# A change to a kernel

A Trainium2 kernel in raw Bass. Each change is traced through the code before it is run; then its result is given, and at the end why.

## The inputs

From the reference program:

~~~python
kernel_name = 'mk_adj_preln_d4_adj_256_60f615'
~~~

The reference program's inputs, by name, type and shape:

~~~text
x: float32 [3327, 256]
adj: float32 [3327, 3327]
L0_gnn_neigh_W: float32 [256, 256]
L0_gnn_lin_W: float32 [256, 512]
L1_gnn_W_proj: float32 [256, 256]
L1_gnn_b_proj: float32 [256]
L1_gnn_W_gcn: float32 [256, 256]
L1_gnn_b_gcn: float32 [256]
L2_gnn_W1: float32 [256, 32]
L2_gnn_W2: float32 [32, 256, 256]
L2_gnn_b: float32 [32, 256]
L3_gnn_W1: float32 [256, 256]
L3_gnn_b1: float32 [256]
L3_gnn_W2: float32 [256, 256]
L3_gnn_b2: float32 [256]
L3_gnn_W3: float32 [256, 256]
L3_gnn_b3: float32 [256]
L3_gnn_g1: float32 [256]
L3_gnn_be1: float32 [256]
L3_gnn_g2: float32 [256]
L3_gnn_be2: float32 [256]
L3_gnn_g3: float32 [256]
L3_gnn_be3: float32 [256]
~~~

## The kernel

This version passes the check below. Parts that the changes do not touch are left out, as marked.

~~~python
from contextlib import ExitStack
import concourse.bass as bass
from concourse import mybir
F32 = mybir.dt.float32
F32R = mybir.dt.float32r
BF16 = mybir.dt.bfloat16
I32 = mybir.dt.int32
ALU = mybir.AluOpType
ACT = mybir.ActivationFunctionType
AX = mybir.AxisListType
P = 128
N = 3327
T = (N + P - 1) // P
# ... lines 14 to 16 left out
HB = T // 2
# ... lines 18 to 23 left out
LAYER0, LAYER1, LAYER2, LAYER3A, LAYER3B, LAYER3C = range(6)
# ... lines 25 to 29 left out
class Tile:
# ... lines 31 to 33 left out
    def next(self):
        return Tile(self.u, 1) if self.s == 0 else Tile(self.u + 1, 0)
    def prev(self):
        return Tile(self.u, 0) if self.s == 1 else Tile(self.u - 1, 1)
    def before(self, t):
        return not isinstance(self.t, int) or self.t < t
LAST = Tile(T // 2 - 1, 1)
def tiles(eng, step, tail=2, pairs=1, before_tail=None):
# ... lines 42 to 49 left out
    for t in range(T - tail, T):
        step(Tile(t // 2, t % 2) if t < T - 1 else LAST)
def beyond(value):
    return not isinstance(value, int) or value > 0
def column(buf, t):
    return buf[:, t:t + 1] if isinstance(t, int) else buf[:, bass.ds(t, 1)]
def build(nc, x, adjn, adjb, adjf, neigh_w, lin_wt, w_proj, b_proj, w_gcn, b_gcn, e_w1, e_w2, e_b, w1, b1, w2, b2, w3, b3,
          g1, be1, g2, be2, g3, be3, out):
    with ExitStack() as ctx:
# ... lines 59 to 71 left out
        half = HB * P
# ... lines 73 to 147 left out
        bank = [ctx.enter_context(nc.psum_tensor(f"bank{i}", [P, 512], F32)) for i in range(8)]
# ... lines 149 to 184 left out
        proj_done, tanh_done, h2hi_ready, h2lo_ready = (
            sem("proj_done"), sem("tanh_done"), sem("h2hi_ready"), sem("h2lo_ready"))
        dense_done, dense_kept = sem("dense_done"), sem("dense_kept")
# ... lines 188 to 198 left out
        DENSE = (LAYER0, LAYER1, LAYER2, LAYER3A, LAYER3B)
# ... lines 200 to 210 left out
        def cross_of(p, s):
            return pcross[s][:, 0:F] if p == LAYER0 else pacc[s][:, F:2 * F]
# ... lines 213 to 221 left out
        def weight(w, k=None):
            return WONE[:, :, :] if k is None else W[:, :, k * F:(k + 1) * F], w.rearrange("(a p) f -> p a f", p=P)
        def spread(buf, v):
            return buf[:, :], v.rearrange("(a f) -> a f", a=1).to_broadcast([P, F])
        loads_of = {
            LAYER0: [weight(w_proj, 0), weight(w_gcn, 1)],
# ... lines 228 to 236 left out
        def _(sp):
# ... lines 238 to 243 left out
            def load_all(p, source, first=0):
                with sp.Fori(first, T // 2) as u:
# ... lines 246 to 253 left out
            load(LAYER0, Tile(0, 0), adjb)
# ... lines 255 to 258 left out
            load(LAYER0, Tile(0, 1), adjb)
            load_all(LAYER0, adjb, 1)
# ... lines 261 to 291 left out
        def _(pool):
# ... lines 293 to 318 left out
            for p in ALL:
# ... lines 320 to 328 left out
                def norm(k):
                    n = T * p + k.t
                    if p == LAYER0 and k is LAST:
# ... lines 332 to 341 left out
                    if beyond(n):
# ... lines 343 to 354 left out
        def _(act):
# ... lines 356 to 362 left out
            def squashed(p, k, q):
                if p == LAYER1:
                    raw = raw_of(p, k, q)
                    act.wait_ge(sq_ready, 2 * k.t + q + 1)
                    nc.scalar.activation(raw, raw, ACT.Tanh).then_inc(th_ready, 1)
            def hi(p, k, q):
                n = 2 * T * p + 2 * k.t + q
                if p == LAYER1:
                    act.wait_ge(th_ready, 2 * k.t + q + 1)
                else:
                    act.wait_ge(raw_in[2 * k.s + q], raw_landed(p, k))
                act.wait_ge(hi_used, n + 1)
                act.wait_ge(lo_ready, n + 3)
                nc.scalar.activation(HI[:, q, :], raw_of(p, k, q), ACT.Copy).then_inc(hi_ready, 1)
            def cross(p, k):
                n = T * p + k.t
                act.wait_ge(lo_used, PRIME + 2 * (n + 1))
                if beyond(n):
                    act.wait_ge(sum_ready, n)
                nc.scalar.activation(CROSS[:, :], cross_of(p, k.s), ACT.Copy).then_inc(cross_ready, 1)
            def row(p, k):
                n = T * p + k.t
                if p < LAYER3A:
                    act.wait_ge(nmr_done, n + 1)
                    if beyond(n):
                        act.wait_ge(rt_done, n)
                    nc.scalar.activation(ROW[:, :], X[:, k.t, :], ACT.Relu, bias=NMR[:, 0:1],
                                         scale=RSTD[:, 0:1]).then_inc(row_ready, 1)
                elif p < LAYER3C:
                    act.wait_ge(row_ready, n + 1)
                    nc.scalar.activation(R[:, k.t, :], ROW[:, :], ACT.Copy).then_inc(row_kept, 1)
            def turned(p, k):
                n = T * p + k.t
                if p == LAYER3C:
                    return
                act.wait_ge(rt_done, n + 1)
                if beyond(n):
                    act.wait_ge(dense_done, n)
                if p == LAYER1 and beyond(k.t):
                    act.wait_ge(ht_kept, k.t)
                nc.scalar.activation(HTHI[:, :], pt[:, 0:F], ACT.Copy).then_inc(hthi_ready, 1)
            def dense_1(p, k):
# ... lines 405 to 410 stand in the diff
                    act.wait_ge(tanh_done, 2 * k.t + 2)
                    if beyond(k.t):
                        act.wait_ge(dense_done, k.t)
                    nc.scalar.activation(H2HI[:, :], H2[:, :], ACT.Copy).then_inc(h2hi_ready, 1)
                if p == LAYER1:
                    act.wait_ge(dense_done, n + 1)
                    nc.scalar.activation(NODE[:, k.t, :], pd[:, 0:K], ACT.Copy).then_inc(dense_kept, 1)
                if p == LAYER3C:
                    act.wait_ge(out_ready, k.t + 1)
                    act.dma_start(out[k.t], X[:, k.t, :]).then_inc(out_done, 16)
            def dense_2(p, k):
                if p == LAYER0:
                    act.wait_ge(dense_done, k.t + 1)
                    nc.scalar.activation(HN[:, k.t, :], pd[:, F:2 * F], ACT.Copy).then_inc(dense_kept, 1)
            def cut_h(p, j):
                act.wait_ge(lo_used, PRIME + 2 * T * p - (j < HB))
                src = cut_source(p)
                if p == LAYER2:
                    act.wait_ge(ein_added, EIN_PRIME + 2 * T * (E_GROUPS - 1) + min(2 * j + 3, 2 * T))
                    act.wait_ge(ein_done, EIN_PRIME + T * E_GROUPS)
                else:
                    act.wait_ge(dense_kept, T * (p - 1) + j + 1)
                if p in L3:
                    nc.scalar.activation(hi_of(j), src[:, j, :], ACT.Copy, scale=DINV[:, j:j + 1]).then_inc(split_hi, 1)
                else:
                    nc.scalar.activation(hi_of(j), src[:, j, :], ACT.Copy).then_inc(split_hi, 1)
            def cut_some(p, j0, j1):
                for j in range(j0, j1):
                    cut_h(p, j)
            def params(p):
                if p == LAYER0:
                    act.wait_ge(dense0_done, T)
                    act.wait_ge(w_lo, 1)
                else:
                    act.wait_ge(row_ready, T * p)
                    act.wait_ge(dense_done, past(p, DENSE))
                    act.wait_ge(dense_kept, past(p, DENSE))
                for dst, src in loads_of[p]:
                    act.dma_start(dst, src).then_inc(par_in, 16)
            def weights_hi(p):
                if p not in (LAYER1, LAYER3C):
                    act.wait_ge(par_in, par_count(p))
                    whole, high = (W, WHI) if p == LAYER0 else (WONE, WONE_CUT[0])
# ... lines 454 to 460 left out
            def row0(k):
                act.wait_ge(nmr0_done, k.t + 1)
                if beyond(k.t - 1):
# ... lines 464 to 466 left out
            def turned0(k):
                act.wait_ge(rt0_done, k.t + 1)
                if beyond(k.t - 1):
# ... lines 470 to 474 left out
            def step0(k):
                if k.before(T - 1):
                    turned0(k.next())
                if beyond(k.t):
                    keep0(k.prev())
                if k.before(T - 3):
                    row0(k.next().next().next())
            first = Tile(0, 0)
            row0(first)
            row0(first.next())
            turned0(first)
            row0(first.next().next())
            tiles(act, step0, TAIL, 2, lambda: hi(LAYER0, first, 0))
            keep0(LAST)
            hi(LAYER0, first, 1)
            act.wait_ge(const_in, 48)
            nc.scalar.activation(ENHI[:, :, :], EN[:, :, :], ACT.Copy).then_inc(w_hi, 1)
            params(LAYER0)
            weights_hi(LAYER0)
            def general():
                act.wait_ge(flag_done, 1)
                flag = act.value_load(FLAG[0:1, 0:1], min_val=0, max_val=1)
                with act.If(flag):
                    with act.Fori(0, T) as t:
                        act.wait_ge(fsq_done, t + 1)
                        nc.scalar.activation(FVAL[:, :], FTMP[:, :], ACT.Tanh).then_inc(fval_done, 1)
                        for b in range(FBLOCKS):
                            w = min(4 * P, NP - 4 * P * b)
                            act.wait_ge(fturned, FBLOCKS * t + b + 1)
                            nc.scalar.activation(FTMP[:, 4 * P * b:4 * P * b + w], pturn[b % 2][:, 0:w],
                                                 ACT.Copy).then_inc(fout_ready, 1)
                act.wait_ge(flag_done, 1)
            for p in ALL:
                if p == LAYER2:
                    act.wait_ge(ht_kept, T)
                    act.wait_ge(lo_used, PRIME + 2 * T * p)
                    def cut_e(g, s):
                        act.wait_ge(ew_in[s], 16 * (g + 1))
                        act.wait_ge(ein_done, T * (2 * g + s + 1))
                        nc.scalar.activation(EHI[:, s, :, :], EW[:, s, :, :], ACT.Copy).then_inc(ehi_ready, 1)
                    cut_e(0, 0)
                    for j in range(T):
                        nc.scalar.activation(hi_of(j), HN[:, j, :], ACT.Copy).then_inc(split_hi, 1)
                    cut_e(0, 1)
                    with act.Fori(1, E_GROUPS // 2) as g:
                        cut_e(g, 0)
                        cut_e(g, 1)
                    act.wait_ge(ein_done, EIN_PRIME + T * E_GROUPS)
                if p == LAYER2:
                    hi(p, first, 0)
                    for j in range(HB):
                        cut_h(p, j)
                    hi(p, first, 1)
# ... lines 528 to 534 stand in the diff
                    old = beyond(k.t)
                    new = k.before(T - 1)
                    if old:
                        cross(p, k.prev())
                    if new:
                        squashed(p, k.next(), 0)
                        hi(p, k.next(), 0)
                    if beyond(k.t - 1):
                        dense_2(p, k.prev().prev())
                    if old:
                        row(p, k.prev())
                    if new:
                        squashed(p, k.next(), 1)
                    if old:
                        turned(p, k.prev())
                    if new:
                        hi(p, k.next(), 1)
                    if old:
# ... lines 553 to 575 stand in the diff
                    for j in range(HB):
                        cut_h(after, j)
                cross(p, LAST)
                if after:
                    hi(after, first, 0)
                dense_2(p, LAST.prev())
                row(p, LAST)
                if after:
                    hi(after, first, 1)
                turned(p, LAST)
                dense_1(p, LAST)
                dense_2(p, LAST)
                if after:
                    for j in range(HB, T):
                        cut_h(after, j)
                if p != LAYER3C:
                    params(p + 1)
                if after:
                    weights_hi(after)
            act.wait_ge(out_done, 16 * T)
        @block.vector
        def _(dve):
            nc.vector.memset(H[:, :, F:F + ONE].bitcast(F32), 1.0).then_inc(ones_set, 1)
            nc.vector.memset(ONEB[:, :], 1.0).then_inc(ones_set, 1)
            def positive(p, k, q):
                if p == LAYER0:
                    n = 2 * k.t + q
                    dve.wait_ge(raw_in[2 * k.s + q], raw_landed(p, k))
                    dve.wait_ge(nz_used, n + 1)
                    nc.vector.tensor_scalar(NZ[:, q, :], raw_of(p, k, q), 0.0, None, ALU.is_gt).then_inc(nz_ready, 1)
            def squared(p, k, q):
                if p == LAYER1:
                    raw = raw_of(p, k, q)
                    dve.wait_ge(raw_in[2 * k.s + q], raw_landed(p, k))
                    nc.vector.scalar_tensor_tensor(out=raw, in0=raw, scalar=0.0, in1=raw, op0=ALU.max,
                                                   op1=ALU.mult).then_inc(sq_ready, 1)
            def lo(p, k, q):
                n = 2 * T * p + 2 * k.t + q
                dve.wait_ge(hi_ready, n + 1)
                dve.wait_ge(lo_used, n + 1)
                nc.vector.tensor_tensor(LO[:, q, :], raw_of(p, k, q), HI[:, q, :].bitcast(F32),
                                        ALU.subtract).then_inc(lo_ready, 1)
            def sums(p, k):
                n, t = T * p + k.t, k.t
                if p == LAYER0:
                    deg = pacc[k.s][:, F:F + 1]
                    dve.wait_ge(lo_used, PRIME + 2 * (n + 1))
                    nc.vector.tensor_copy(column(DEG, t), deg).then_inc(deg_kept, 1)
                    nc.vector.tensor_scalar(RDEG[:, :], deg, 1.0, None, ALU.add).then_inc(deg1_kept, 1)
                    dve.wait_ge(deg1_kept, t + 1)
                    nc.vector.reciprocal(RDEG[:, :], RDEG[:, :]).then_inc(rdeg_kept, 1)
                if p == LAYER1:
                    dve.wait_ge(crossb_ready, t + 1)
                dve.wait_ge(cross_ready, n + 1)
                nc.vector.tensor_tensor(SUM[:, :], main_of(p, k.s), CROSS[:, :], ALU.add).then_inc(sum_ready, 1)
                dve.wait_ge(sum_ready, n + 1)
                if p == LAYER0:
                    dve.wait_ge(rdeg_kept, t + 1)
                    nc.vector.scalar_tensor_tensor(out=X[:, t, :], in0=SUM[:, :], scalar=RDEG[:, 0:1],
                                                   in1=X[:, t, :], op0=ALU.mult, op1=ALU.add).then_inc(y_ready, 1)
                elif p in (LAYER1, LAYER2):
                    nc.vector.scalar_tensor_tensor(out=X[:, t, :], in0=SUM[:, :], scalar=0.0, in1=X[:, t, :],
                                                   op0=ALU.max, op1=ALU.add).then_inc(y_ready, 1)
                else:
                    nc.vector.tensor_scalar(SUM2[:, :], SUM[:, :], 0.0, column(DINV, t), ALU.max,
                                            ALU.mult).then_inc(sum2_ready, 1)
                    dve.wait_ge(sum2_ready, past(p, L3) + t + 1)
                    nc.vector.tensor_tensor(Y[:, :], SUM2[:, :], R[:, t, :], ALU.add).then_inc(y_ready, 1)
                dve.wait_ge(y_ready, n + 1)
                nc.vector.memset(IDLE[:, 0:1], 0.0)
                nc.vector.bn_stats(ST[:, :], Y[:, :] if p in L3 else X[:, t, :]).then_inc(st_done, 1)
                if beyond(n):
                    dve.wait_ge(nmr_done, n)
                dve.wait_ge(st_done, n + 1)
                nc.vector.memset(IDLE[:, 1:2], 0.0)
                nc.vector.bn_aggr(MV[:, :], ST[:, :]).then_inc(mv_done, 1)
            def counted(p, k):
                if p == LAYER0:
                    dve.wait_ge(nz_used, PRIME + 2 * (k.t + 1))
                    nc.vector.tensor_copy(column(CNT, k.t), pcnt[k.s][:, 0:1]).then_inc(cnt_kept, 1)
            def scaled(p, k):
# ... lines 657 to 666 left out
                if p != LAYER3C:
                    dve.wait_ge(rt_done, n)
                    if beyond(m):
# ... lines 670 to 675 left out
            def turned(p, k):
                if p == LAYER3C:
                    return
                dve.wait_ge(hthi_ready, T * p + k.t + 1)
                nc.vector.tensor_tensor(HTLO[:, :], pt[:, 0:F], HTHI[:, :].bitcast(F32), ALU.subtract).then_inc(
                    htlo_ready, 1)
            def dense(p, k):
                if p == LAYER0:
                    dve.wait_ge(h2hi_ready, k.t + 1)
                    nc.vector.tensor_tensor(H2LO[:, :], H2[:, :], H2HI[:, :].bitcast(F32), ALU.subtract).then_inc(
                        h2lo_ready, 1)
                if p in (LAYER2, LAYER3A, LAYER3B):
                    dve.wait_ge(dense_done, T * p + k.t + 1)
                    nc.vector.tensor_tensor((R if p == LAYER2 else HN)[:, k.t, :], pd[:, 0:F], BIAS[:, :],
                                            ALU.add).then_inc(dense_kept, 1)
            def node(p, k):
                if p == LAYER2:
                    if beyond(k.t):
# ... lines 694 to 705 left out
            def cut_some(p, j0, j1):
                for j in range(j0, j1):
                    cut_h(p, j)
            cuts = [2]
            def weights_lo(p):
                if p in (LAYER0, LAYER2, LAYER3A, LAYER3B):
                    cuts[0] += 1
                    dve.wait_ge(w_hi, cuts[0])
                    whole, high, low = (W, WHI[:, :, :], WLO) if p == LAYER0 else (WONE, *WONE_CUT)
                    nc.vector.tensor_tensor(low[:, :, :], whole[:, :, :], high.bitcast(F32), ALU.subtract).then_inc(w_lo, 1)
                dve.wait_ge(par_in, par_count(p))
# ... lines 717 to 725 left out
            def turned0(k):
                dve.wait_ge(hthi0, k.t + 1)
                if beyond(k.t - 1):
# ... lines 729 to 737 left out
            def step0(k):
                if k.before(T - 1):
                    turned0(k.next())
                if k.before(T - AHEAD):
                    stats0(Tile(k.u + AHEAD // 2, k.s))
                if beyond(k.t):
                    keep0(k.prev())
                if k.before(T - AHEAD):
                    moments0(Tile(k.u + AHEAD // 2, k.s))
            first = Tile(0, 0)
# ... lines 748 to 752 left out
            turned0(first)
            tiles(dve, step0, TAIL, 2)
            keep0(LAST)
            for q in range(2):
                positive(LAYER0, first, q)
                lo(LAYER0, first, q)
            dve.wait_ge(w_hi, 2)
            nc.vector.tensor_tensor(ENLO[:, :, :], EN[:, :, :], ENHI[:, :, :].bitcast(F32), ALU.subtract).then_inc(w_lo, 1)
            weights_lo(LAYER0)
            def general():
# ... lines 763 to 818 left out
            for p in ALL:
                if p == LAYER2:
# ... lines 821 to 825 left out
                        nc.vector.scalar_tensor_tensor(out=ACC[:, t, :], in0=pein[t % 4][:, k * F:(k + 1) * F],
                                                       scalar=column(NODE[:, t, :], 2 * i + k), in1=ACC[:, t, :],
                                                       op0=ALU.mult, op1=ALU.add).then_inc(ein_added, 1)
                    def group(i, s, more=True):
                        done = EIN_PRIME + i * 2 * T
                        for t in range(T):
                            if t == T // 3 and more:
                                cut_e(i + 1, 1 - s)
                            dve.wait_ge(ein_done, EIN_PRIME + i * T + t + 1)
                            dve.wait_ge(ein_added, done)
                            add(i, t, 0)
                            if t:
                                dve.wait_ge(ein_added, done + max(2 * t - 2, 1))
                                add(i, t - 1, 1)
                        dve.wait_ge(ein_added, done + 2 * T - 2)
                        add(i, T - 1, 1)
                    cut_e(0, 0)
                    for j in range(T):
                        dve.wait_ge(split_hi, T + j + 1)
                        nc.vector.tensor_tensor(lo_of(j), HN[:, j, :], hi_of(j).bitcast(F32), ALU.subtract).then_inc(
                            split_lo, 1)
                    dve.wait_ge(acc_zero, 1)
                    dve.wait_ge(dense_kept, 2 * T)
                    with dve.Fori(0, E_GROUPS // 2 - 1) as g:
                        group(2 * g, 0)
                        group(2 * g + 1, 1)
                    group(E_GROUPS - 2, 0)
                    group(E_GROUPS - 1, 1, more=False)
                early = p <= LAYER1
                if p == LAYER2:
                    lo(p, first, 0)
                    for j in range(HB):
                        cut_h(p, j)
                    node(p, first)
# ... lines 860 to 868 stand in the diff
                        lo(p, k, 1)
                    if new:
                        squared(p, k.next(), 1)
                        positive(p, k.next(), 0)
                    if new and early:
                        lo(p, k.next(), 0)
                    if old:
                        scaled(p, k.prev())
                    if new:
                        if not early:
                            lo(p, k.next(), 0)
                        node(p, k.next())
                        positive(p, k.next(), 1)
                    if old:
                        turned(p, k.prev())
                    if k.before(T - 2):
                        squared(p, k.next().next(), 0)
                    if new and early:
                        lo(p, k.next(), 1)
                    if old:
                        dense(p, k.prev())
# ... lines 890 to 909 stand in the diff
                    for j in range(HB):
                        cut_h(after, j)
                sums(p, LAST)
                if after:
                    lo(after, first, 0)
                scaled(p, LAST)
                turned(p, LAST)
                dense(p, LAST)
                if after:
                    for j in range(HB, T):
                        cut_h(after, j)
                    weights_lo(after)
        @block.tensor
        def _(pe):
            def cut_product(psum, lhs, rhs):
                for a in range(C):
                    for i, (l, r) in enumerate(((0, 0), (0, 1), (1, 0))):
                        mm = nc.tensor.matmul(psum, lhs(l, a), rhs(r, a), start=a == 0 and i == 0,
                                              stop=a == C - 1 and i == 2)
                return mm
            def part(p, k, q, low):
                n = 2 * T * p + 2 * k.t + q
                s = k.s
                end = q == 1
                def cut_is_there(j):
                    if p and isinstance(k.t, int) and k.t == 0:
                        pe.wait_ge(split_lo, cuts_before(p) + q * HB + j + 1)
                if not low:
                    pe.wait_ge(hi_ready, n + 1)
                    for j in range(HB):
                        if p == LAYER1 and q == 1 and j == HB - 4 and isinstance(k.t, int) and k.t == 0:
                            dense_b(LAYER0, LAST)
                        lhs = HI[:, q, j * P:(j + 1) * P]
                        b = q * HB + j
                        cut_is_there(j)
                        begin = q == 0 and j == 0
                        if p == LAYER0:
                            nc.tensor.matmul(pacc[s][:, 0:F + 2], lhs, H[:, b, 0:F + 2], start=begin,
                                             stop=end and j == HB - 1)
                            mm = nc.tensor.matmul(pcross[s][:, 0:F], lhs, lo_of(b), start=begin,
                                                  stop=end and j == HB - 1)
                        else:
                            both = bass.AP(H, b * HC, [[T * HC, P], [F + ONE, 2], [1, F]])
                            mm = nc.tensor.matmul(pacc[s][:, :], lhs, both, start=begin, stop=end and j == HB - 1)
                    mm.then_inc(hi_used, 1)
                else:
                    w = F + 2 if p == LAYER0 else F
                    pe.wait_ge(lo_ready, RAW_PRIME + n + 1)
                    for j in range(HB):
                        mm = nc.tensor.matmul(pacc[s][:, 0:w], LO[:, q, j * P:(j + 1) * P], H[:, q * HB + j, 0:w],
                                              start=False, stop=False, skip_group_check=True)
                    mm.then_inc(lo_used, 1)
            def count(p, k):
                if p == LAYER0:
                    for q in range(2):
                        pe.wait_ge(nz_ready, 2 * k.t + q + 1)
                        for j in range(HB):
                            mm = nc.tensor.matmul(pcnt[k.s][:, 0:2], NZ[:, q, j * P:(j + 1) * P], ONEB[:, :],
                                                  start=q == 0 and j == 0, stop=q == 1 and j == HB - 1)
                        mm.then_inc(nz_used, 1)
            def turn(p, k):
                n = T * p + k.t
                if p == LAYER3C:
                    return
                pe.wait_ge(row_ready, n + 1)
                if beyond(n):
                    pe.wait_ge(htlo_ready, n)
                for a in range(C):
                    mm = nc.tensor.transpose(pt[:, a * P:(a + 1) * P], ROW[:, a * P:(a + 1) * P], IDN[:, :])
                mm.then_inc(rt_done, 1)
            cuts_of = {LAYER0: 3, LAYER1: 3, LAYER2: 4, LAYER3A: 5, LAYER3B: 6}
            w = (WHI, WLO)
            ht = (HTHI, HTLO)
            h2 = (H2HI, H2LO)
            def dense_a(p, k):
                n = T * p + k.t
                if p == LAYER3C:
# ... lines 987 to 995 stand in the diff
                    mm.then_inc(proj_done, 1)
                elif p == LAYER1:
                    cut_product(pd[:, 0:K], lambda l, a: ht[l][:, a * P:(a + 1) * P],
                                lambda r, a: (ENHI, ENLO)[r][:, a, :]).then_inc(dense_done, 1)
                else:
                    cut_product(pd[:, 0:F], lambda l, a: ht[l][:, a * P:(a + 1) * P],
                                lambda r, a: WONE_CUT[r][:, a, :]).then_inc(dense_done, 1)
# ... lines 1003 to 1008 stand in the diff
            for f in range(C):
                for a in range(C):
                    mm = nc.tensor.matmul(pd[:, f * F:(f + 1) * F], R[:, T - 4 + a, f * P:(f + 1) * P],
                                          R[:, T - 2 + a, :],
                                          start=a == 0, stop=a == C - 1)
            mm.then_inc(wc_done, 1)
            rows, hthi, htlo = [ROW, Y], [HTHI, H2HI], [HTLO, H2LO]
            def turn0(k):
                pe.wait_ge(row0_ready, k.t + 1)
                if beyond(k.t - 1):
                    pe.wait_ge(htlo0, k.t - 1)
                for a in range(C):
                    mm = nc.tensor.transpose(prow[k.s][:, a * P:(a + 1) * P], rows[k.s][:, a * P:(a + 1) * P],
                                             IDN[:, :])
                mm.then_inc(rt0_done, 1)
            def step0(k):
                if k.before(T - 2):
                    turn0(k.next().next())
                pe.wait_ge(htlo0, k.t + 1)
                if beyond(k.t - 1):
                    pe.wait_ge(h0_lo, k.t - 1)
                    pe.wait_ge(x0_added, k.t - 1)
                cut = (hthi[k.s], htlo[k.s])
                cut_product(pden[k.s][:, :], lambda l, a: cut[l][:, a * P:(a + 1) * P],
                            lambda r, a: w[r][:, a, :]).then_inc(dense0_done, 1)
            pe.wait_ge(ident_set, 4)
            turn0(Tile(0, 0))
            turn0(Tile(0, 1))
            pe.wait_ge(w_lo, 1)
            tiles(pe, step0, TAIL, 2)
            pe.wait_ge(h0_lo, T)
            pe.wait_ge(x0_added, T)
            pe.wait_ge(ones_set, 2)
            pe.wait_ge(const_in, 48)
            def general():
                pe.wait_ge(flag_done, 1)
                flag = pe.value_load(FLAG[0:1, 0:1], min_val=0, max_val=1)
                with pe.If(flag):
                    with pe.Fori(0, T) as t:
                        pe.wait_ge(fkeep_done, t + 1)
                        for b in range(FBLOCKS):
                            if b >= 2:
                                pe.wait_ge(fout_ready, FBLOCKS * t + b - 1)
                            for c in range(4 * b, min(4 * b + 4, T)):
                                mm = nc.tensor.transpose(pturn[b % 2][:, (c % 4) * P:(c % 4 + 1) * P],
                                                         FROW[:, c * P:(c + 1) * P], IDN[:, :])
                            mm.then_inc(fturned, 1)
                pe.wait_ge(flag_done, 1)
            for p in ALL:
                if p == LAYER2:
                    pe.wait_ge(cnt_kept, T)
                    def group(i, s):
                        pe.wait_ge(elo_ready, i + 1)
                        for t in range(T):
                            last = t - 4 if t >= 4 else max(v for v in range(T) if v % 4 == t)
                            done = EIN_PRIME + (i - (t < 4)) * 2 * T
                            pe.wait_ge(split_lo, T + t + 1)
                            pe.wait_ge(ein_added, done + min(2 * last + 3, 2 * T))
                            left = (H[:, t, 0:F], lo_of(t))
                            cut_product(pein[t % 4][:, :], lambda l, a: left[l][:, a * P:(a + 1) * P],
                                        lambda r, a: (EHI, ELO)[r][:, s, a, :]).then_inc(ein_done, 1)
                    with pe.Fori(0, E_GROUPS // 2) as g:
                        group(2 * g, 0)
                        group(2 * g + 1, 1)
                def step(k):
                    n = T * p + k.t
                    if p == LAYER2:
                        pe.wait_ge(nst_ready, k.t + 1)
                        if beyond(k.t):
                            pe.wait_ge(ntt_ready, k.t)
                        nc.tensor.transpose(pnode[:, 0:P], NST[:, :], IDN[:, :]).then_inc(nt_done, 1)
                    if beyond(n - 1):
                        pe.wait_ge(sum_ready, n - 1)
                        if p == LAYER0:
                            pe.wait_ge(cnt_kept, k.t - 1)
# ... lines 1084 to 1091 stand in the diff
                    if overlaps:
                        if p != LAYER1:
# ... lines 1094 to 1112 stand in the diff
def kernel(**inputs):
    import numpy as np
    import concourse.bacc as bacc
    from concourse.bass_utils import run_bass_kernel_spmd
    a = {k: np.asarray(v) for k, v in inputs.items()}
    x = np.zeros((NP, F), np.float32)
    x[:N] = a["x"]
    adj = np.zeros((NP, NP), np.float32)
    adj[:N, :N] = a["adj"]
    arrays = {
        "x": x.reshape(T, P, F).transpose(1, 0, 2).reshape(P, T * F),
        "adjn": adj.reshape(T, P, NP),
        "adjb": adj.reshape(T, P, T, P).transpose(0, 3, 2, 1).reshape(T, P, NP),
        "neigh_w": a["L0_gnn_neigh_W"],
        "lin_wt": a["L0_gnn_lin_W"].T,
        "w_proj": a["L1_gnn_W_proj"], "b_proj": a["L1_gnn_b_proj"].reshape(C, P).T,
        "w_gcn": a["L1_gnn_W_gcn"], "b_gcn": a["L1_gnn_b_gcn"],
        "e_w1": a["L2_gnn_W1"],
        "e_w2": a["L2_gnn_W2"].reshape(K // 2, 2, C, P, F).transpose(0, 3, 2, 1, 4).reshape(K // 2, P, C, 2 * F),
        "e_b": a["L2_gnn_b"],
        "w1": a["L3_gnn_W1"], "b1": a["L3_gnn_b1"], "w2": a["L3_gnn_W2"], "b2": a["L3_gnn_b2"],
        "w3": a["L3_gnn_W3"], "b3": a["L3_gnn_b3"],
        "g1": a["L3_gnn_g1"], "be1": a["L3_gnn_be1"], "g2": a["L3_gnn_g2"], "be2": a["L3_gnn_be2"],
        "g3": a["L3_gnn_g3"], "be3": a["L3_gnn_be3"],
    }
    nc = bacc.Bacc("TRN2", target_bir_lowering=False, num_devices=1)
    feed, args = {}, {}
    for name, array in arrays.items():
        array = np.ascontiguousarray(array)
        feed[f"in_{name}"] = array
        args[name] = nc.dram_tensor(f"in_{name}", array.shape, mybir.dt.from_np(array.dtype), kind="ExternalInput").ap()
    out = nc.dram_tensor("out", (T, P, F), F32, kind="ExternalOutput").ap()
    adjf = nc.dram_tensor("adj_top", (T, P, NP), F32, kind="Internal").ap()
    build(nc, out=out, adjf=adjf, **args)
    r = run_bass_kernel_spmd(nc, [feed], core_ids=[0])
    return r.results[0]["out"].reshape(NP, F)[:N]
~~~

## The check

Each version is built for the chip and then run in the instruction-level simulator with its race detector on. The run must end, and the outputs must be finite and agree with the reference within bounds. A version can fail by a data race, a semaphore race, a deadlock, NaN or inf, wrong values, a read of memory that it has not written, or a refusal by the build. The simulator fills memory that was never written with NaN and refuses most reads of bytes that still belong to an earlier tile.

## Change 1, to the kernel above

~~~diff
--- before.py
+++ after.py
@@ -405,6 +405,8 @@
                 n = T * p + k.t
                 if p == LAYER0:
                     act.wait_ge(proj_done, k.t + 1)
+                    if beyond(k.t):
+                        act.wait_ge(h2lo_ready, k.t)
                     for a in range(C):
                         nc.scalar.activation(H2[:, a * P:(a + 1) * P], pd[:, a * P:(a + 1) * P], ACT.Tanh,
                                              bias=BPC[:, a:a + 1]).then_inc(tanh_done, 1)
@@ -528,7 +530,34 @@
                     for j in range(HB, T):
                         cut_h(p, j)
                     weights_hi(p)
+                def into_layer1():
+                    prev = LAST.prev()
+                    cross(LAYER0, prev)
+                    dense_2(LAYER0, prev.prev())
+                    row(LAYER0, prev)
+                    general()
+                    cut_some(LAYER1, 0, 6)
+                    squashed(LAYER1, first, 0)
+                    hi(LAYER1, first, 0)
+                    turned(LAYER0, prev)
+                    cross(LAYER0, LAST)
+                    cut_some(LAYER1, 6, HB)
+                    row(LAYER0, LAST)
+                    squashed(LAYER1, first, 1)
+                    dense_1(LAYER0, prev)
+                    turned(LAYER0, LAST)
+                    hi(LAYER1, first, 1)
+                    dense_2(LAYER0, prev)
+                    cut_some(LAYER1, HB, T - 4)
+                    dense_1(LAYER0, LAST)
+                    cut_some(LAYER1, T - 4, T - 1)
+                    dense_2(LAYER0, LAST)
+                    cut_some(LAYER1, T - 1, T)
+                    params(LAYER1)
                 def step(k):
+                    if p == LAYER0 and k is LAST:
+                        into_layer1()
+                        return
                     if p == LAYER2:
                         act.wait_ge(nt_done, k.t + 1)
                         nc.scalar.activation(NTT[:, :], pnode[:, 0:P], ACT.Copy).then_inc(ntt_ready, 1)
@@ -553,23 +582,6 @@
                         dense_1(p, k.prev())
                 tiles(act, step)
                 if p == LAYER0:
-                    general()
-                    squashed(LAYER1, first, 0)
-                    hi(LAYER1, first, 0)
-                    squashed(LAYER1, first, 1)
-                    cut_some(LAYER1, 0, HB)
-                    cross(p, LAST)
-                    dense_2(p, LAST.prev())
-                    cut_some(LAYER1, HB, HB + 4)
-                    row(p, LAST)
-                    hi(LAYER1, first, 1)
-                    turned(p, LAST)
-                    cut_some(LAYER1, HB + 4, T - 3)
-                    dense_1(p, LAST)
-                    cut_some(LAYER1, T - 3, T - 1)
-                    dense_2(p, LAST)
-                    cut_some(LAYER1, T - 1, T)
-                    params(LAYER1)
                     continue
                 after = p + 1 if p + 1 in OVERLAP else None
                 if after:
@@ -860,9 +872,32 @@
                     for j in range(HB, T):
                         cut_h(p, j)
                     weights_lo(p)
+                def into_layer1():
+                    prev = LAST.prev()
+                    sums(LAYER0, prev)
+                    counted(LAYER0, LAST)
+                    general()
+                    squared(LAYER1, first, 0)
+                    cut_some(LAYER1, 0, 6)
+                    squared(LAYER1, first, 1)
+                    turned(LAYER0, prev)
+                    lo(LAYER1, first, 0)
+                    cut_some(LAYER1, 6, HB)
+                    sums(LAYER0, LAST)
+                    dense(LAYER0, prev)
+                    turned(LAYER0, LAST)
+                    lo(LAYER1, first, 1)
+                    cut_some(LAYER1, HB, T - 4)
+                    dense(LAYER0, LAST)
+                    squared(LAYER1, first.next(), 0)
+                    cut_some(LAYER1, T - 4, T)
+                    weights_lo(LAYER1)
                 def step(k):
                     old = beyond(k.t)
                     new = k.before(T - 1)
+                    if p == LAYER0 and k is LAST:
+                        into_layer1()
+                        return
                     if old:
                         sums(p, k.prev())
                     if not early:
@@ -890,20 +925,6 @@
                     counted(p, k)
                 tiles(dve, step)
                 if p == LAYER0:
-                    general()
-                    squared(LAYER1, first, 0)
-                    squared(LAYER1, first, 1)
-                    cut_some(LAYER1, 0, HB)
-                    lo(LAYER1, first, 0)
-                    sums(p, LAST)
-                    cut_some(LAYER1, HB, HB + 3)
-                    turned(p, LAST)
-                    cut_some(LAYER1, HB + 3, T - 3)
-                    dense(p, LAST)
-                    lo(LAYER1, first, 1)
-                    cut_some(LAYER1, T - 3, T)
-                    squared(LAYER1, first.next(), 0)
-                    weights_lo(LAYER1)
                     continue
                 after = p + 1 if p + 1 in OVERLAP else None
                 if after:
@@ -987,9 +1008,11 @@
                     return
                 pe.wait_ge(htlo_ready, n + 1)
                 pe.wait_ge(w_lo, cuts_of[p])
-                if beyond(n):
+                if beyond(n) and p != LAYER0:
                     pe.wait_ge(dense_kept, n)
                 if p == LAYER0:
+                    if beyond(n):
+                        pe.wait_ge(tanh_done, 2 * n)
                     for b in range(C):
                         mm = cut_product(pd[:, b * P:(b + 1) * P], lambda l, a: w[l][:, a, b * P:(b + 1) * P],
                                          lambda r, a: ht[r][:, a * P:(a + 1) * P])
@@ -1003,6 +1026,8 @@
             def dense_b(p, k):
                 if p == LAYER0:
                     pe.wait_ge(h2lo_ready, k.t + 1)
+                    if beyond(k.t):
+                        pe.wait_ge(dense_kept, k.t)
                     cut_product(pd[:, F:2 * F], lambda l, a: h2[l][:, a * P:(a + 1) * P],
                                 lambda r, a: w[r][:, a, F:2 * F]).then_inc(dense_done, 1)
             pe.wait_ge(w0_in, 48)
@@ -1084,8 +1109,11 @@
                     overlaps = p in OVERLAP and not beyond(k.t)
                     part(p, k, 0, False)
                     if overlaps and p == LAYER1:
+                        dense_a(p - 1, LAST.prev())
                         turn(p - 1, LAST)
                     part(p, k, 0, True)
+                    if overlaps and p == LAYER1:
+                        dense_b(p - 1, LAST.prev())
                     count(p, k)
                     if beyond(k.t - 1):
                         dense_b(p, k.prev().prev())
@@ -1094,19 +1122,20 @@
                             turn(p - 1, LAST)
                         dense_a(p - 1, LAST)
                     part(p, k, 1, False)
-                    if beyond(k.t):
+                    into_layer1 = p == LAYER0 and k is LAST
+                    if beyond(k.t) and not into_layer1:
                         turn(p, k.prev())
                     if p == LAYER2:
                         pe.wait_ge(ntt_ready, k.t + 1)
                         nc.tensor.matmul(pacc[k.s][:, 0:F], NTT[:, :], NB[:, :], start=False, stop=False,
                                          skip_group_check=True)
                     part(p, k, 1, True)
-                    if beyond(k.t):
+                    if into_layer1:
+                        general()
+                        turn(p, k.prev())
+                    elif beyond(k.t):
                         dense_a(p, k.prev())
                 tiles(pe, step)
-                if p == LAYER0:
-                    dense_b(p, LAST.prev())
-                    general()
                 if p + 1 not in OVERLAP:
                     turn(p, LAST)
                     dense_a(p, LAST)
~~~

### Trace

1. Hunks in order.
- ACT `dense_1`: new `wait_ge(h2lo_ready, k.t)` before the Tanh into `H2`.
- ACT `into_layer1` replaces the LAYER0 step for `LAST` and the old tail; it covers tiles 23, 24, 25 of LAYER0 and tile 0 of LAYER1.
- ACT old tail removed.
- DVE `into_layer1` replaces the step for `LAST` and the old tail.
- DVE old tail removed.
- PE `dense_a`: for LAYER0 the `dense_kept` wait is replaced by `tanh_done >= 2*n`; touches `pd[:, 0:F]`.
- PE `dense_b`: new `dense_kept >= k.t`; touches `pd[:, F:2*F]`.
- PE step: `dense_a(LAYER0, 24)` and `dense_b(LAYER0, 24)` move into LAYER1 tile 0; `general()` and `turn(24)` move to the end of step 25.

2. Numbers. N = 3327, T = 26, HB = 13, `LAST` is tile 25, `prev` is tile 24. F = 256 and C = 2 follow from `both` covering 2F = 512 columns and `tanh_done` counting `2 * k.t + 2`. `dense_a` writes `pd[:, 0:256]`, `dense_b` writes `pd[:, 256:512]`. `dense_2` reads up to column 512, so `pd` is 512 fp32 wide. The allocations are `[P, 512]` F32, one 2 KiB bank each. The line binding `pd` is left out, but one name spans both halves, so they share a bank over all 128 partitions.

3. Does DVE `into_layer1` drop work? The replaced step called `scaled(p, k.prev())`, and the new list has no `scaled`. The old tail also ran tile 25 without `scaled`. For p < LAYER3A `row_ready` is raised by ACT `row`, which waits on `nmr_done` from the pool. The body of `scaled` is left out. `sums` 24 and 25, `counted` 25, `turned` 24 and 25 and `dense` 24 and 25 each appear once, so the printed counts are kept.

4. The steady-state PE order in LAYER0, step k: `part(k,0,hi)`, `part(k,0,lo)`, `count(k)`, `dense_b(k-2)`, `part(k,1,hi)`, `turn(k-1)`, `part(k,1,lo)`, `dense_a(k-1)`. The ACT order in step k: `cross(k-1)`, `hi(k+1,0)`, `dense_2(k-2)`, `row(k-1)`, `turned(k-1)`, `hi(k+1,1)`, `dense_1(k-1)`. These loop bodies run the changed `dense_a` and `dense_b` on every trip.

5. With the `dense_kept` wait gone, is the PE write `dense_a(j)` still ordered after the ACT read `dense_2(j-1)` of the same bank? Take k = 2. PE writes `dense_b(0)` into `pd[:, 256:512]`, ACT `dense_2(0)` reads it, and PE `dense_a(1)` writes `pd[:, 0:256]`. The old wait was `dense_kept >= 1`, raised by that very copy. The new wait `tanh_done >= 2` covers only the Tanh of tile 0, issued in ACT step 1, before `dense_2(0)`. Besides `w_lo`, the remaining wait is `htlo_ready >= 2`. DVE `turned(1)` raises it after `hthi_ready >= 2`, raised on completion of ACT `turned(1)`. ACT issues `dense_2(0)`, then `row(1)`, then `turned(1)`.

6. The chain is therefore: `dense_2(0)` issued, a later ACT instruction completes, PE writes. The Trainium skill, PSUM — Partial Sum Buffer, says that the ScalarE queue is strict FIFO and that an engine-attached increment fires on completion of its own instruction. It does not state that an earlier ACT read is complete when a later one completes, and it warns that PSUM must be guarded by bank and quadrant, not by address. No wait on `dense_kept` lies between: ACT `row` waits on `nmr_done` and `rt_done`, `turned` on `rt_done` and `dense_done`. The first `dense_kept >= 1` on PE is now in `dense_b(1)`, in step 3, after `dense_a(1)`. In time, two ACT instructions and a PE round trip separate the accesses, and the bytes are disjoint. The steady state holds only through ACT queue order; the question stays open.

7. The tail order. PE: step 25 runs `dense_b(23)`, `part(25,1,·)`, `general`, `turn(24)`. LAYER1 tile 0 runs `part(0,0,hi)`, `dense_a(24)`, `turn(25)`, `part(0,0,lo)`, `dense_b(24)`, `dense_a(25)`, then `part(0,1,hi)` with `dense_b(25)` at j = 9.

8. Is `dense_a(25)` ordered against `dense_2(24)`? PE `dense_b(24)` raises `dense_done` to 25. The next PE work is `dense_a(25)` (`count` is empty for LAYER1, `beyond(-1)` is false). Its waits: `htlo_ready >= 26`, `w_lo`, `tanh_done >= 50`. `tanh_done` 50 comes from ACT `dense_1(24)`. `htlo_ready` 26 comes through ACT `turned(25)`, which waits `dense_done >= 25`. ACT then runs `hi(LAYER1, first, 1)` and `dense_2(LAYER0, prev)`, whose only wait is `dense_done >= 25`, already met. So after ACT `turned(25)`, DVE `turned(25)` releases PE to write `pd[:, 0:256]`, while ACT goes on to read `pd[:, 256:512]`.

9. Does `hi(LAYER1, first, 1)` order them? n = 53. It waits `th_ready >= 2`, `hi_used >= 54` and `lo_ready >= 56`. `hi_used` and `lo_ready` carry primes whose values are left out. With the buffer `HI[:, 1]` last used by LAYER0 tile 25 half 1, the waits concern PE and DVE work issued before `dense_a(25)`; the same call stood before `turned(LAST)` in the old tail, so it cannot depend on `dense_a(25)`. Nothing makes `dense_2(24)` wait for `proj_done` 26, and nothing makes `dense_a(25)` wait for `dense_kept` 25. Here even queue order is absent: the ACT read follows the instruction that releases PE. A PE write and an ACT read of one bank, all four quadrants, are unordered. The same skill page states that disjoint columns of one bank and quadrant still collide.

10. Deadlock before that point? ACT `cut_some(LAYER1, 0, 6)` waits `lo_used >= PRIME + 51` and `dense_kept` up to 6. PE reaches `lo(25,0)` early in step 25, so this is met. `part(25,1,lo)` needs only `lo_ready`, given in DVE step 24. `turn(24)` needs ACT `row(24)`, issued before ACT `general`. PE `part(L1,0,0,hi)` needs cuts 0 to 12: ACT issues 6 to 12 after `turned(24)` and `cross(25)`, which need `turn(24)` and `lo_used` PRIME + 52, both earlier on PE. DVE issues its cuts 6 to 12 after `turned(24)` and `lo(L1,0,0)`, also satisfiable. ACT `dense_1(24)` needs `dense_a(24)`, which needs `htlo_ready` 25, given. `turned(25)` needs `dense_b(24)`, which needs DVE `dense(24)` after `sums(25)`, with no dependence on `turned(25)`. Cuts 13 to 21 precede `dense_1(25)`, and `dense_b(25)` at j = 9 precedes cut 22 on PE. `dense_2(25)` precedes cut 25. The printed waits form no cycle. The bodies of DVE `general` and `cut_h` are left out.

11. One overwrite to test: ACT cut 0 writes `hi_of(0)` in `H` after `lo_used >= PRIME + 51`, i.e. after `lo(25,0)`; the remaining LAYER0 matmuls read b = 13 to 25. Closed by `- (j < HB)`. The new `h2lo_ready` wait guards `H2` against DVE `dense(k-1)` and is met a step earlier. `pt` is guarded by `turn` waiting `htlo_ready >= n`.

12. Weighing. The unordered pair `dense_a(LAYER0, 25)` and `dense_2(LAYER0, 24)` on the bank of `pd` exists on every schedule. The steady-state pair in step 6 rests on queue order alone and would be met earlier, with the same class. No deadlock was found in the printed lines. The forecast is a PSUM bank conflict reported as a data race.

Verdict before the run: it fails with a data race (chance of passing: 24 in 100).

### Result

The version failed with a data race.

~~~text
PsumBankConflict: PSUM bank conflict (core 0): PE WRITE(bank3) and the earlier Activation READ(bank3) both use PSUM bank 3, partitions 0-31, and nothing orders them: the earlier instruction is Activation instruction #331 and engine PE is only synchronized with Activation instructions through #329.
Prior Instruction I-1823 : ACT Activation wait:S[dense_done]>=25 out=[dt.float32@HN_set+6144:[[6656, 128], [1, 256]]] in=[dt.float32@bank3_set+256:[[512, 128], [1, 256]], 0, 1, 0] func=ActivationFunctionType.Copy  update:S[dense_kept]++1
Current Instruction I-8045 :  PE Matmult wait:S[tanh_done]>=50 out=[dt.float32@bank3_set:[[512, 128], [1, 128]]] in=[dt.float32r@HTHI_set:[[256, 128], [1, 128]], dt.float32r@WHI_set:[[1024, 128], [1, 128]]] start_tensor_calc=True stop_tensor_calc=False tile_size=(128, 128) tile_position=(0, 0) 
~~~

## Trying a fix

Step 8 found this pair: Activation #331, the copy that waits dense_done>=25, is dense_2(24) reading bank3 from column 256; the PE Matmult waiting tanh_done>=50 is dense_a(25). PE is synchronized only through #329. PE needs dense_kept>=25 for LAST; earlier tiles have dense_2 before turned.

~~~diff
--- before.py
+++ after.py
@@ -1014,4 +1014,6 @@
                     if beyond(n):
                         pe.wait_ge(tanh_done, 2 * n)
+                    if k is LAST:
+                        pe.wait_ge(dense_kept, n)
                     for b in range(C):
                         mm = cut_product(pd[:, b * P:(b + 1) * P], lambda l, a: w[l][:, a, b * P:(b + 1) * P],
~~~

For LAST, n is 25, so PE writes bank3 only after the copy of tile 24 completes. That copy needs dense_done 25 from dense_b(24), issued earlier on PE; hi(LAYER1, first, 1) before it needs work that also precedes dense_a(25), so no cycle appears. The next dense_kept increment follows dense_b(25), after the wait. Left-out lines and a later hidden conflict remain the risk. Chance of passing: 86 in 100.

The patched version passed the check.

The run confirms that a `dense_kept` wait for `LAST` removes the conflict and closes no cycle of waits; the patched version was not run on a chip. It cures the fault and gives up the overlap of `dense_a(25)` with the copy of tile 24 and with `hi(LAYER1, first, 1)`, which ACT issues just before that copy. That `hi(LAYER1, first, 1)` closes no cycle rested on left-out primes. Earlier LAYER0 tiles still rest on ACT queue order; waiting for `dense_kept` there too would order them directly.

## Why change 1 failed

The deciding rule is in the Trainium skill, PSUM — Partial Sum Buffer: two engines must be kept apart by bank and quadrant, even on disjoint columns. Before the change, `if beyond(n): pe.wait_ge(dense_kept, n)` in `dense_a` protected LAYER0 too, and the old ACT tail issued `dense_2` of the tile before `LAST` ahead of `turned(p, LAST)`.

A chip would be harmed where the two accesses overlap in time, with a collision error and likely wrong `HN` data (not run).

The trace in hindsight. The forecast before the run was right. Steps 8 and 9 decided it, and they hold.

The result confirms step 2's inference that both halves of `pd` share one bank. It settles step 6's doubt for the checker: the steady-state pairs drew no report in either run, and the message counts PE as synchronized "through" an ACT instruction, so queue order was accepted. That settles nothing about the chip.

Step 3 rested on the left-out body of `scaled`, step 9 on left-out primes, and step 10 on left-out DVE `general` and `cut_h`.

To carry over. When a wait before a PSUM access is narrowed to the columns that the access touches, list every other engine's access to the same bank in the same 32-partition quadrants and check that each is still ordered, in hand-reordered tail code as well as in the steady loop.
